# Group normalisation, eight-head self-attention and output projection with a residual

A Trainium2 kernel in raw Bass, and a series of changes to it. Each change is traced through the code, then its result is given.

The kernel runs 64 iterations, one per pair of heads, each with two steps x and eight key-tile slots s. In every slot Tensor forms logits, Scalar takes the exponential into p_f and its fp16 part p_h, Vector or Pool makes the remainder p_l, and Tensor accumulates both into the three banks of o_ps two slots later. Listed units (projections, row maxima, transposes, group statistics) run between these products; each takes one of three fill banks by its unit number, with fill_ready counted by Tensor and fill_free by Vector. Sync streams weights and activations, and xs, xn_h and xn_l prepare the next batch while the current one runs. All order between engines comes from semaphores such as pv_done, ph_done, r_done and o_low_done.

## The inputs

The reference program's inputs, by name, type and shape:

~~~text
x: float32 [16, 512, 32, 32]
L0_conv_gn_scale: float32 [512]
L0_conv_gn_bias: float32 [512]
L0_conv_w_qkv: float32 [1536, 512]
L0_conv_b_qkv: float32 [1536]
L0_conv_w_proj: float32 [512, 512]
L0_conv_b_proj: float32 [512]
~~~

## The kernel

This version passes the check below. Parts that the changes do not touch are left out, as marked.

~~~python
from contextlib import ExitStack
import concourse.bass as bass
from concourse import mybir
F32 = mybir.dt.float32
F32R = mybir.dt.float32r
F16 = mybir.dt.float16
ALU = mybir.AluOpType
ACT = mybir.ActivationFunctionType
AX = mybir.AxisListType
B, C, T = 16, 512, 1024
HEADS, DH = 8, 64
GROUPS, EPS = 32, 1e-5
P = 128
KT = C // P
PAIRS = HEADS // 2
ITERS = B * PAIRS
NS = T // P
HALF = 512
QK_SCALE = float(DH) ** -0.25
XN_MAX = 128.0
V_RANGE = 32768.0
P_SHIFT = 4 * 0.6931471805599453
VW = 2 * DH + 2
OT_BANK = 3
PL_ON_DVE = (0, 1, 7)
def slots_of(i_static, x, tail, prep, xprep):
    y = 1 - x
    slots = [[] for _ in range(NS)]
    if prep:
        slots[0] += [("qk", y, 0)]
        slots[1] += [("qk", y, 1)]
        for k in range(4):
            slots[3 + k] += [("max", y, tt, u) for tt in (2 * k, 2 * k + 1) for u in (0, 1)]
        slots[7] += [("m", y)]
    if x == 0:
        if xprep:
            slots[1] += [("mean",)]
        slots[2] += [("vt", 1)]
        if xprep:
            slots[3] += [("var",)]
        if tail:
            slots[3] += [("ot", 0)]
            slots[4] += [("ot", 1)]
            slots[6] += [("proj", 0)]
            slots[7] += [("proj", 1), ("proj", 2), ("proj", 3)]
    else:
        if tail:
            slots[0] += [("proj", 4)]
            slots[1] += [("proj", 5)]
        if prep:
            slots[2] += [("v", 0)]
            slots[3] += [("v", 1)]
            slots[4] += [("vt", 0)]
        if tail:
            slots[5] += [("proj", 6)]
            slots[6] += [("proj", 7)]
    return slots
class Part:
    def __init__(self, base, first, last, tail, prep, xprep, steps=(0, 1)):
        self.base, self.first, self.last = base, first, last
        self.tail, self.prep, self.xprep, self.steps = tail, prep, xprep, steps
# ... lines 62 to 73 left out
    def number(self, i, u, x):
        return self.base + (i - self.first) * self.per + self.index[u, x]
    def start(self, i):
        return self.base + (i - self.first) * self.per
    def bank(self, u, x):
        return (self.base + self.index[u, x]) % 3
def parts_after(base):
    parts = []
    def add(first, last, **k):
        parts.append(Part(parts[-1].end if parts else base, first, last, **k))
    add(-1, -1, tail=False, prep=True, xprep=False, steps=(1,))
    add(0, 0, tail=False, prep=True, xprep=True)
    add(1, ITERS - PAIRS - 1, tail=True, prep=True, xprep=True)
    for i in range(ITERS - PAIRS, ITERS - 1):
        add(i, i, tail=True, prep=True, xprep=False)
    add(ITERS - 1, ITERS - 1, tail=True, prep=False, xprep=False)
    return parts
def attention_block(nc, x_in, gn_scale, gn_bias, w_qkv, b_qkv, w_proj, b_proj,
                    ident_in, group_in, mask_in, out, w_dram):
    ctx = ExitStack()
    def sb(name, shape, dt=F32):
        return ctx.enter_context(nc.sbuf_tensor(name, shape, dt))
    def sem(name):
        return ctx.enter_context(nc.semaphore(name))
    with ctx:
# ... lines 99 to 142 left out
        logits = ctx.enter_context(nc.psum_tensor("logits", [P, T], F32))
        o_ps = ctx.enter_context(nc.psum_tensor("o_ps", [P, 3 * HALF], F32))
        fill = [ctx.enter_context(nc.psum_tensor(f"fill{k}", [P, HALF], F32)) for k in range(3)]
# ... lines 146 to 191 left out
        NQK, NV, NP = HEADS, PAIRS, KT
        NW = NQK + NV + NP
        def w_rows(n):
            if n < NQK:
                r = n * 3 * DH
                return [(w_qkv[r:r + P, :], b_qkv[r:r + P], 0, P)]
            if n < NQK + NV:
                return [(w_qkv[r:r + DH, :], b_qkv[r:r + DH], x * DH, DH)
                        for x in range(2) for r in [(2 * (n - NQK) + x) * 3 * DH + 2 * DH]]
            r = (n - NQK - NV) * P
            return [(w_proj[r:r + P, :], b_proj[r:r + P], 0, P)]
        def w_loads(n):
            return len(w_rows(n))
# ... lines 205 to 215 left out
        def for_parts(eng, body):
            for part in parts:
                if part.first == part.last:
                    body(part, part.first)
                else:
                    with eng.Fori(part.first, part.last + 1) as i:
                        body(part, i)
        def wait(eng, s, value):
            if isinstance(value, int) and value <= 0:
                return
            eng.wait_ge(s, value)
        def o_tile(tt, a, b):
            at = (tt // OT_BANK) * HALF + (tt % OT_BANK) * VW
            return o_ps[:, at + a:at + b]
        def o_tiles(a, b):
            return o_ps[:, :].rearrange("p (g w) -> p g w", g=3)[:, :, 0:OT_BANK * VW] \
                .rearrange("p g (t w) -> p g t w", t=OT_BANK)[:, :, :, a:b]
        def nine(t):
            return t[:, :].rearrange("p (g t d) -> p g t d", g=3, t=OT_BANK)
        def v_cols(x, a, b):
            return v_t[x][:, :].rearrange("p (s w) -> p s w", s=NS)[:, :, a:b]
        def xn_at(t, batch, j, a, n):
            return t[:, bass.ds((batch % 2) * (KT * T) + j * T + a, n)]
        def wait_low(eng, n, s):
            k, s4 = (n, s - 4) if s >= 4 else (n - 1, s + 4)
            on_dve = s4 in PL_ON_DVE
            same = [t for t in range(NS) if (t in PL_ON_DVE) == on_dve]
            count = k * len(same) + same.index(s4) + 1
            wait(eng, pl_dve if on_dve else pl_pool, count)
        def wait_low_of(eng, n, s):
            on_dve = s in PL_ON_DVE
            same = [t for t in range(NS) if (t in PL_ON_DVE) == on_dve]
            eng.wait_ge(pl_dve if on_dve else pl_pool, n * len(same) + same.index(s) + 1)
        def wait_apart(eng, s, value):
            if isinstance(value, int):
                return wait(eng, s, value)
            value = eng.to_reg(value)
            eng.wait_ge(const_set, 6 + CONST_DVE)
            eng.wait_ge(s, value)
        block = ctx.enter_context(nc.Block())
        @block.sync
        def _(eng):
            eng.dma_start(ident[:, :], ident_in).then_inc(const_loaded, 16)
            eng.dma_start(group_mean[:, :], group_in).then_inc(const_loaded, 16)
            eng.dma_start(own_tile[:, :], mask_in).then_inc(const_loaded, 16)
            eng.dma_start(gamma, gn_scale.rearrange("(a n) -> a n", a=1).to_broadcast([P, C])).then_inc(const_loaded, 16)
            eng.dma_start(beta, gn_bias.rearrange("(a n) -> a n", a=1).to_broadcast([P, C])).then_inc(const_loaded, 16)
            for n in range(NW):
                for _, bias, p0, k in w_rows(n):
                    eng.dma_start(b_cols[p0:p0 + k, n:n + 1], bias.rearrange("(p a) -> p a", a=1))\
                        .then_inc(const_loaded, 16)
            for n in range(NW):
                if n >= 2:
                    eng.wait_ge(fill_ready, number_of["wt", n - 2] + 1)
                for src, _, p0, k in w_rows(n):
                    eng.dma_start(raw[n % 2][p0:p0 + k, :], src).then_inc(w_loaded[n % 2], 16)
# ... lines 272 to 276 left out
            for j in range(1, KT):
                eng.wait_ge(xn_lo, j)
                eng.dma_start(xs[:, :], x_in[0, j * P:(j + 1) * P, :]).then_inc(xs_in, 16)
            for k in range(2):
                eng.wait_ge(w_stored[k], 16 * NW)
            eng.dma_start(w_qk[0][:, :].bitcast(F32), w_dram[0, :, 0, :]).then_inc(wqk_in[0], 16)
            eng.dma_start(w_v[:, :].bitcast(F32), w_dram[0, :, 2, :]).then_inc(wv_in, 16)
            def loads(part, i, closes=False):
                if part.xprep:
                    wait(eng, xn_lo, KT + i)
                    eng.dma_start(xs[:, :], x_in[i // PAIRS + 1, bass.ds((i % PAIRS) * P, P), :])\
                        .then_inc(xs_in, 16)
                if part.tail:
                    wait(eng, at_hi, 2 * (i - 1) + 1)
                    eng.dma_start(w_p[:, :].bitcast(F32), w_dram[(i - 1) % PAIRS, :, 3, :]).then_inc(wp_in, 16)
                if i_max(part) < ITERS - 1:
                    wait(eng, qk_hi, 4 * (2 * i + 1) + 4)
                    eng.dma_start(w_qk[1][:, :].bitcast(F32), w_dram[(i + 1) % PAIRS, :, 1, :]).then_inc(wqk_in[1], 16)
                if i_max(part) < ITERS - 2:
                    wait(eng, qk_hi, 4 * (2 * i + 2) + 4)
                    eng.dma_start(w_qk[0][:, :].bitcast(F32), w_dram[(i + 2) % PAIRS, :, 0, :]).then_inc(wqk_in[0], 16)
                    wait(eng, vt_hi, 2 * (i + 1) + 1)
                    eng.dma_start(w_v[:, :].bitcast(F32), w_dram[(i + 2) % PAIRS, :, 2, :]).then_inc(wv_in, 16)
                if closes:
                    finish_batch(part, i)
            def i_max(part):
                return part.last
            def finish_batch(part, i):
                b = i // PAIRS
                for o in range(KT):
                    u = ("proj", 2 * o + 1)
                    eng.wait_ge(fill_free, part.number(i, u, 0 if o < 2 else 1) + 1)
                    eng.dma_start(out[b - 1, o * P:(o + 1) * P, :], acc[:, o * T:(o + 1) * T])\
                        .then_inc(acc_out, 16)
                for o in range(KT):
                    eng.wait_ge(acc_out, 16 * KT * b)
                    eng.dma_start(acc[:, o * T:(o + 1) * T], x_in[b, o * P:(o + 1) * P, :])\
                        .then_inc(acc_in, 16)
# ... lines 315 to 327 left out
            for o in range(KT):
                eng.wait_ge(fill_free, epilogue + 2 + 2 * o + 2)
                eng.dma_start(out[B - 1, o * P:(o + 1) * P, :], acc[:, o * T:(o + 1) * T])\
                    .then_inc(acc_out, 16)
            eng.wait_ge(acc_out, 16 * KT * B)
        @block.gpsimd
        def _(eng):
# ... lines 335 to 340 left out
            def inverse_std(n, number):
                eng.wait_ge(fill_free, number + 1)
                wait(eng, y_done, n)
                eng.tensor_tensor(rstd[:, :], var_eps[:, :], minus_half[:, :], ALU.pow)\
                    .then_inc(rstd_done, 1)
            def norm_tile(n, batch, j):
                eng.wait_ge(xn_hi, n + 1)
                eng.tensor_tensor(xn_at(xn_l, batch, j, 0, T), xs[:, :],
                                  xn_at(xn_h, batch, j, 0, T).bitcast(F32), ALU.subtract)\
                    .then_inc(xn_lo, 1)
            eng.wait_ge(const_set, 6 + CONST_DVE)
            for j in range(KT):
                inverse_std(j, number_of["var", j])
                norm_tile(j, 0, j)
            def low_parts(i, x, s):
                g = (2 * i + x) * NS + s
                eng.wait_ge(ph_done, g + 1)
                wait(eng, pv_done, g - 3)
                r = (s % 4) * T
                eng.tensor_tensor(p_l[:, r:r + T], p_f[:, r:r + T], p_h[:, r:r + T], ALU.subtract)\
                    .then_inc(pl_pool, 1)
            def body(part, i):
                if part.first < 0:
                    return
                for x in range(2):
                    for s in range(NS):
                        if s not in PL_ON_DVE:
                            low_parts(i, x, s)
                        if x == 0 and s == 3 and part.xprep:
                            inverse_std(i + KT, part.number(i, ("var",), 0))
                        if x == 0 and s == 5 and part.xprep:
                            norm_tile(i + KT, i // PAIRS + 1, i % PAIRS)
            for_parts(eng, body)
        @block.scalar
        def _(eng):
            eng.wait_ge(const_set, 6 + CONST_DVE)
            for n in range(NW):
                u = number_of["wt", n]
                eng.wait_ge(fill_ready, u + 1)
                if n >= 2:
                    eng.wait_ge(w_stored[n % 2], 32 * (n // 2))
                ps = fill[u % 3]
                if n < NQK:
# ... lines 384 to 386 left out
                else:
# ... lines 388 to 390 left out
                    if o >= 1:
                        eng.wait_ge(fill_ready, number_of["pb", o - 1] + 1)
                    eng.activation(wt_f, ps[:, :], ACT.Copy).then_inc(wt_raw, 1)
                    for k in range(KT):
                        a = eng.activation(st_h[n % 2][:, k * P:(k + 1) * P], ps[:, k * P:(k + 1) * P],
                                           ACT.Copy, scale=v_inv[:, k:k + 1])
                    a.then_inc(wt_hi, 1)
                wait(eng, wt_hi, n + 1)
                wait(eng, fill_free, u + 1)
                for part, st in enumerate((st_h, st_l)):
                    if n < NQK:
# ... lines 402 to 411 left out
            def norm_tile(n, batch, j):
                wait_apart(eng, y_done, n + 1)
                eng.activation(xn_at(xn_h, batch, j, 0, T), xs[:, :], ACT.Copy).then_inc(xn_hi, 1)
            for j in range(KT):
                norm_tile(j, 0, j)
            def body(part, i):
                att = part.first >= 0
                for x in part.steps:
                    y = 1 - x
                    n = 2 * i + x
                    for s in range(NS):
                        g = n * NS + s
                        r = (s % 4) * T
                        if att:
                            eng.wait_ge(logits_ready, g + 1)
                            wait(eng, exp_done, g - 3)
                            wait(eng, ph_done, g - 3)
                            wait_low(eng, n, s)
                            eng.activation(p_f[:, r:r + T], logits[:, :], ACT.Exp, bias=p_shift[:, :])\
                                .then_inc(exp_done, 1)
                            eng.wait_ge(exp_done, g + 1)
                            wait(eng, pv_done, g - 3)
                            eng.activation(p_h[:, r:r + T], p_f[:, r:r + T], ACT.Copy).then_inc(ph_done, 1)
                        if s == 1 and (att and not (x == 0 and part.first == 0)):
                            eng.wait_ge(pv_done, n * NS)
                            wait(eng, o_sum_done, n - 1)
                            eng.wait_ge(r_done, n)
                            eng.activation(nine(o_low), o_tiles(DH + 1, 2 * DH + 1), ACT.Copy)\
                                .then_inc(o_low_done, 1)
                        for u in part.slots[x][s]:
                            ps = fill[part.bank(u, x)]
                            if u[0] in ("qk", "vt", "ot"):
                                wait_apart(eng, fill_ready, part.number(i, u, x) + 1)
                            if u[0] == "qk":
                                h, c = u[1], u[2] * HALF
                                head = (n + 1) % HEADS
                                for dst, lo, hi in ((a_q[h], 0, DH), (a_k[h], DH, P)):
                                    eng.activation(dst[lo:hi, c:c + HALF], ps[lo:hi, :], ACT.Identity,
                                                   bias=qk_bias[lo:hi, bass.ds(head, 1)])\
                                        .then_inc(qk_hi, 1)
                            elif u[0] == "vt":
                                eng.activation(v_cols(u[1], 0, DH),
                                               ps[:, :].rearrange("p (s d) -> p s d", s=NS), ACT.Copy)\
                                    .then_inc(vt_hi, 1)
                            elif u[0] == "ot":
                                c = u[1] * HALF
                                eng.activation(at_h[:, c:c + HALF], ps[:, :], ACT.Copy).then_inc(at_hi, 1)
                        if s == 1 and part.slots[x][1] and ("qk", y, 1) in part.slots[x][1]:
                            eng.wait_ge(qk_hi, 4 * (n + 1) + 4)
                            eng.dma_start(a_k[y][0:DH, :].bitcast(F32), a_k[y][DH:P, :].bitcast(F32)).then_inc(dup_k[y], 16)
                            eng.dma_start(b_q[y][0:DH, :].bitcast(F32), a_q[y][0:DH, :].bitcast(F32)).then_inc(dup_q[y], 16)
                        if x == 0 and s == 5 and part.xprep:
                            norm_tile(i + KT, i // PAIRS + 1, i % PAIRS)
            for_parts(eng, body)
            last = 2 * ITERS
            eng.wait_ge(pv_done, last * NS)
            eng.wait_ge(o_sum_done, last - 1)
            eng.wait_ge(r_done, last)
            eng.activation(nine(o_low), o_tiles(DH + 1, 2 * DH + 1), ACT.Copy).then_inc(o_low_done, 1)
            for h in range(2):
                u = epilogue + h
                eng.wait_ge(fill_ready, u + 1)
                eng.activation(at_h[:, h * HALF:(h + 1) * HALF], fill[u % 3][:, :], ACT.Copy)\
                    .then_inc(at_hi, 1)
        @block.vector
        def _(eng):
            eng.memset(o_ps[:, :], 1.0).then_inc(const_set, 1)
            eng.wait_ge(const_set, 6 + 1)
            for x in range(2):
                for u in range(2):
# ... lines 482 to 485 left out
            def step(a):
                nonlocal count
                count += 1
                a.then_inc(w_steps, 1)
                eng.wait_ge(w_steps, count)
            seen = [0, 0]
            for n in range(NW):
# ... lines 493 to 495 left out
                if n < NQK + NV:
                    if n >= 2:
                        eng.wait_ge(fill_ready, number_of["wt", n - 2] + 1)
                    step(eng.tensor_tensor_reduce(out=waste, in0=w, in1=beta, scale=1.0, scalar=0.0,
                                                  op0=ALU.mult, op1=ALU.add, accum_out=dots[:, n:n + 1]))
# ... lines 501 to 505 left out
                    else:
# ... lines 507 to 515 left out
                        eng.tensor_scalar(scaled[n % 2], scaled[n % 2], v_scl[:, p:p + 1],
                                          None, ALU.mult).then_inc(w_scaled, 1)
                u = number_of["wt", n]
                ps = fill[u % 3]
# ... lines 520 to 540 left out
            def stats(n):
                eng.wait_ge(xs_in, 16 * (n + 1))
                for h in range(2):
                    a = eng.bn_stats(bn[:, 6 * h:6 * h + 6], xs[:, h * HALF:(h + 1) * HALF])
                a.then_inc(bn_done, 1)
                wait_apart(eng, bn_done, 2 * n + 1)
                eng.bn_aggr(mv[:, :], bn[:, :]).then_inc(bn_done, 1)
            def mean_unit(n, number, bank):
                eng.wait_ge(fill_ready, number + 1)
                eng.tensor_copy(g_mean[:, :], fill[bank][:, 0:1]).then_inc(fill_free, 1)
                eng.wait_ge(fill_free, number + 1)
                eng.tensor_tensor(dev[:, :], mv[:, 0:1], g_mean[:, :], ALU.subtract).then_inc(x_steps, 1)
                eng.wait_ge(x_steps, 3 * n + 1)
                eng.tensor_tensor(var_in[:, :], dev[:, :], dev[:, :], ALU.mult).then_inc(x_steps, 1)
                eng.wait_ge(x_steps, 3 * n + 2)
                eng.tensor_tensor(var_in[:, :], var_in[:, :], mv[:, 1:2], ALU.add).then_inc(x_steps, 1)
            def var_unit(n, number, bank):
                eng.wait_ge(fill_ready, number + 1)
                eng.tensor_scalar(var_eps[:, :], fill[bank][:, 0:1], EPS, None, ALU.add)\
                    .then_inc(fill_free, 1)
            def normalise(n):
                eng.wait_ge(rstd_done, n + 1)
                eng.tensor_scalar(xs[:, :], xs[:, :], g_mean[:, 0:1], rstd[:, 0:1],
                                  ALU.subtract, ALU.mult).then_inc(y_done, 1)
# ... lines 565 to 569 left out
            def low_parts(n, s):
                g = n * NS + s
                eng.wait_ge(ph_done, g + 1)
                wait(eng, pv_done, g - 3)
                r = (s % 4) * T
                eng.tensor_tensor(p_l[:, r:r + T], p_f[:, r:r + T], p_h[:, r:r + T], ALU.subtract)\
                    .then_inc(pl_dve, 1)
            def output(n):
                eng.wait_ge(pv_done, (n + 1) * NS)
                wait(eng, o_n_done, n)
                eng.reciprocal(r_sum[:, :].rearrange("p (g t a) -> p g t a", g=3, a=1),
                               o_tiles(DH, DH + 1)).then_inc(r_done, 1)
                eng.wait_ge(o_low_done, n + 1)
                eng.tensor_tensor(nine(o_sum), o_tiles(0, DH), nine(o_low), ALU.add)\
                    .then_inc(o_sum_done, 1)
            def normed(n, x):
                eng.wait_ge(o_sum_done, n + 1)
                eng.wait_ge(r_done, n + 1)
                dst = o_n[:, :].rearrange("p (t c) -> p t c", t=NS)[:, :, x * DH:(x + 1) * DH]
                src = o_sum[:, 0:NS * DH].rearrange("p (t d) -> p t d", t=NS)
                rs = r_sum[:, 0:NS].rearrange("p (t a) -> p t a", a=1).to_broadcast([P, NS, DH])
                eng.tensor_tensor(dst, src, rs, ALU.mult).then_inc(o_n_done, 1)
            def attention_sum(u, number, bank, part, i, b):
                o, h = u[1] // 2, u[1] % 2
                eng.wait_ge(fill_ready, number + 1)
                if u[1] == 0:
                    eng.wait_ge(acc_in, 16 * KT * (b + 1))
                c = o * T + h * HALF
                p = (i - 1) % PAIRS
                eng.scalar_tensor_tensor(acc[:, c:c + HALF], fill[bank][:, :],
                                         p_bias[:, bass.ds(p * KT + o, 1)], acc[:, c:c + HALF],
                                         ALU.add, ALU.add).then_inc(fill_free, 1)
            def unit(part, i, x, u):
                n = 2 * i + x
                number, bank = part.number(i, u, x), part.bank(u, x)
                ps = fill[bank]
                if u[0] == "qk":
                    h, half = u[1], u[2]
                    c = half * HALF
                    head = (n + 1) % HEADS
                    eng.wait_ge(qk_hi, 4 * (n + 1) + 2 * half + 1)
                    eng.scalar_tensor_tensor(a_q[h][DH:P, c:c + HALF], ps[0:DH, :],
                                             qk_bias[0:DH, bass.ds(head, 1)],
                                             a_q[h][0:DH, c:c + HALF].bitcast(F32), ALU.add, ALU.subtract)
                    eng.wait_ge(qk_hi, 4 * (n + 1) + 2 * half + 2)
                    eng.scalar_tensor_tensor(b_k[h][0:DH, c:c + HALF], ps[DH:P, :],
                                             qk_bias[DH:P, bass.ds(head, 1)],
                                             a_k[h][DH:P, c:c + HALF].bitcast(F32), ALU.add, ALU.subtract)\
                        .then_inc(fill_free, 1)
                elif u[0] == "max":
                    _, h, tt, half = u
                    eng.wait_ge(fill_ready, number + 1)
                    if (tt, half) == (0, 0):
                        wait(eng, neg_done, n + 1)
                    eng.tensor_reduce(row_max[:, 2 * tt + half:2 * tt + half + 1], ps[:, :], AX.X, ALU.max)\
                        .then_inc(fill_free, 1)
                    if (tt, half) == (NS - 1, 1):
                        eng.wait_ge(fill_free, number + 1)
                        eng.tensor_reduce(neg_max[:, :], row_max[:, :].rearrange("p (t h) -> p t h", h=2),
                                          AX.X, ALU.max, negate=True).then_inc(neg_done, 1)
                elif u[0] == "m":
                    h = u[1]
                    eng.wait_ge(fill_ready, number + 1)
                    src = ps[0:NS, 0:P].rearrange("j (a c) -> j a c", a=1).to_broadcast([NS, NS, P])
                    eng.tensor_tensor(b_q[h][DH:DH + NS, :].rearrange("j (a c) -> j a c", a=NS), src,
                                      own_tile[:, :].rearrange("j (a c) -> j a c", a=NS), ALU.mult)\
                        .then_inc(fill_free, 1)
                elif u[0] == "v":
                    eng.wait_ge(fill_ready, number + 1)
                    eng.tensor_copy(v_f[:, u[1] * HALF:(u[1] + 1) * HALF], ps[:, :]).then_inc(fill_free, 1)
                elif u[0] == "vt":
                    h = u[1]
                    eng.wait_ge(vt_hi, n + 2 if x == 0 else n + 2)
                    eng.tensor_tensor(v_cols(h, DH + 1, 2 * DH + 1),
                                      ps[:, :].rearrange("p (s d) -> p s d", s=NS),
                                      v_cols(h, 0, DH), ALU.subtract).then_inc(fill_free, 1)
                elif u[0] == "ot":
                    c = u[1] * HALF
                    eng.wait_ge(at_hi, 2 * (i - 1) + u[1] + 1)
                    eng.tensor_tensor(at_l[:, c:c + HALF], ps[:, :], at_h[:, c:c + HALF].bitcast(F32),
                                      ALU.subtract).then_inc(fill_free, 1)
                elif u[0] == "proj":
                    attention_sum(u, number, bank, part, i, (i - 1) // PAIRS)
                elif u[0] == "mean":
                    mean_unit(i + KT, number, bank)
                elif u[0] == "var":
                    var_unit(i + KT, number, bank)
            def body(part, i):
                att = part.first >= 0
                for x in part.steps:
                    n = 2 * i + x
                    for s in range(NS):
                        prev = NS - 1 if s == 0 else s - 1
                        first_step = part.first == 0 and x == 0
                        if att and prev in PL_ON_DVE and not (s == 0 and first_step):
                            low_parts(n - 1 if s == 0 else n, prev)
                        if x == 0 and s == 0 and part.xprep:
                            stats(i + KT)
                        if s == 1 and att and not first_step:
                            output(n - 1)
                            normed(n - 1, 1 - x)
                        for u in part.slots[x][s]:
                            unit(part, i, x, u)
                        if x == 0 and s == 4 and part.xprep:
                            normalise(i + KT)
            for_parts(eng, body)
            last = 2 * ITERS
            if NS - 1 in PL_ON_DVE:
                low_parts(last - 1, NS - 1)
            output(last - 1)
            normed(last - 1, 1)
            for h in range(2):
                u = epilogue + h
                c = h * HALF
                eng.wait_ge(at_hi, 2 * (ITERS - 1) + h + 1)
                eng.tensor_tensor(at_l[:, c:c + HALF], fill[u % 3][:, :], at_h[:, c:c + HALF].bitcast(F32),
                                  ALU.subtract).then_inc(fill_free, 1)
            for k in range(2 * KT):
                u = epilogue + 2 + k
                attention_sum(("proj", k), u, u % 3, None, ITERS, B - 1)
        @block.tensor
        def _(eng):
            def bank_free(number):
                wait(eng, fill_free, number - 2)
            eng.wait_ge(const_loaded, 16 * (5 + NW + NV))
            eng.wait_ge(const_set, 6 + CONST_DVE)
            for n in range(NW):
# ... lines 697 to 704 left out
                for k in range(KT):
                    a = eng.transpose(fill[u % 3][:, k * P:(k + 1) * P], src[:, k * P:(k + 1) * P],
                                      ident[:, :])
                a.then_inc(fill_ready, 1)
                if n >= NQK + NV:
                    o = n - NQK - NV
# ... lines 711 to 714 left out
                    for k in range(KT):
                        a = eng.matmul(fill[u % 3][:, 0:1], wt_f[:, k * P:(k + 1) * P],
                                       v_bias[:, k:k + 1], start=k == 0, stop=k == KT - 1)
                    a.then_inc(fill_ready, 1)
            def mean_unit(n, number, bank):
                bank_free(number)
                eng.wait_ge(bn_done, 2 * n + 2)
                eng.matmul(fill[bank][:, 0:1], group_mean[:, :], mv[:, 0:1], start=True, stop=True)\
                    .then_inc(fill_ready, 1)
            def var_unit(n, number, bank):
                bank_free(number)
                eng.wait_ge(x_steps, 3 * n + 3)
                eng.matmul(fill[bank][:, 0:1], group_mean[:, :], var_in[:, :], start=True, stop=True)\
                    .then_inc(fill_ready, 1)
            for j in range(KT):
                mean_unit(j, number_of["mean", j], number_of["mean", j] % 3)
                var_unit(j, number_of["var", j], number_of["var", j] % 3)
            def project(ps, w, batch, half):
                products = [(k, wp, xp) for k in range(KT) for wp, xp in ((0, xn_h), (0, xn_l), (1, xn_h))]
                for m, (k, wp, xp) in enumerate(products):
                    c = wp * C + k * P
                    a = eng.matmul(ps[:, :], w[:, c:c + P], xn_at(xp, batch, k, half * HALF, HALF),
                                   start=m == 0, stop=m == len(products) - 1)
                return a
            def out_product(u, bank):
                o, h = u[1] // 2, u[1] % 2
                c = h * HALF
                for m, (wp, ap) in enumerate(((0, at_h), (0, at_l), (1, at_h))):
                    a = eng.matmul(fill[bank][:, :], w_p[:, wp * C + o * P:wp * C + (o + 1) * P],
                                   ap[:, c:c + HALF], start=m == 0, stop=m == 2)
                a.then_inc(fill_ready, 1)
            def turn_output(u, bank):
                for k in range(4):
                    tt = 4 * u[1] + k
                    a = eng.transpose(fill[bank][:, k * P:(k + 1) * P], o_n[:, tt * P:(tt + 1) * P],
                                      ident[:, :])
                a.then_inc(fill_ready, 1)
            def unit(part, i, x, u):
                number, bank = part.number(i, u, x), part.bank(u, x)
                n = 2 * i + x
                ps = fill[bank]
                if u[0] == "mean":
                    return mean_unit(i + KT, number, bank)
                if u[0] == "var":
                    return var_unit(i + KT, number, bank)
                after = {("vt", 0): ("v", 1), ("max", u[1], 0, 0): ("qk", u[1], 1),
                         ("proj", 0): ("ot", 1)}.get(u)
                due = part.index[u, x] - 2
                if after is not None:
                    due = max(due, part.index[after, x] + 1)
                (wait_apart if u[0] == "vt" else wait)(eng, fill_free, part.start(i) + due)
                if u[0] == "qk":
                    y, half = u[1], u[2]
                    pair = i + x
                    if half == 0:
                        eng.wait_ge(wqk_in[y], 16 * (pair + 1))
                        if y == 0:
                            eng.wait_ge(xn_lo, KT * (pair // PAIRS) + KT)
                    project(ps, w_qk[y], pair // PAIRS, half).then_inc(fill_ready, 1)
                elif u[0] == "v":
                    pair = i + 1
                    if u[1] == 0:
                        eng.wait_ge(wv_in, 16 * (pair + 1))
                    project(ps, w_v, pair // PAIRS, u[1]).then_inc(fill_ready, 1)
                elif u[0] == "vt":
                    h = u[1]
                    r = h * DH
                    for s in range(NS):
                        a = eng.transpose(ps[:, s * DH:(s + 1) * DH], v_f[r:r + DH, s * P:(s + 1) * P],
                                          ident[r:r + DH, r:r + DH])
                    a.then_inc(fill_ready, 1)
                elif u[0] == "max":
                    _, y, tt, half = u
                    if (tt, half) == (0, 0):
                        eng.wait_ge(dup_k[y], 16 * (i + x + 1))
                    eng.matmul(ps[:, :], a_q[y][:, tt * P:(tt + 1) * P],
                               a_k[y][:, half * HALF:(half + 1) * HALF], start=True, stop=True)\
                        .then_inc(fill_ready, 1)
                elif u[0] == "m":
                    eng.wait_ge(neg_done, n + 2)
                    eng.transpose(ps[0:NS, 0:P], neg_max[:, :], ident[:, :]).then_inc(fill_ready, 1)
                elif u[0] == "ot":
                    if u[1] == 0:
                        eng.wait_ge(o_n_done, 2 * i)
                    turn_output(u, bank)
                elif u[0] == "proj":
                    if u[1] == 0:
                        eng.wait_ge(wp_in, 16 * i)
                    out_product(u, bank)
            def scores(part, i, x, s):
                n = 2 * i + x
                g = n * NS + s
                if s == 0:
                    if x == 1:
                        eng.wait_ge(fill_free, part.number(i, ("m", 1), 0) + 1)
                    else:
                        eng.wait_ge(fill_free, part.start(i))
                    eng.wait_ge(dup_q[x], 16 * (i + 1))
                wait(eng, exp_done, g)
                for h in range(2):
                    c = h * HALF
                    eng.matmul(logits[:, c:c + HALF], a_k[x][:, s * P:(s + 1) * P], a_q[x][:, c:c + HALF],
                               start=True, stop=False)
                    a = eng.matmul(logits[:, c:c + HALF], b_k[x][0:DH + NS, s * P:(s + 1) * P],
                                   b_q[x][0:DH + NS, c:c + HALF], start=False, stop=True)
                a.then_inc(logits_ready, 1)
            def values(n, x, s, first, end):
                g = n * NS + s
                if first == 0:
                    if s == 0:
                        wait(eng, o_sum_done, n)
                    wait_low_of(eng, n, s)
                r = (s % 4) * T
                v = v_t[x]
                for tt in range(first, end):
                    c = r + tt * P
                    eng.matmul(o_tile(tt, 0, 2 * DH + 1), p_h[:, c:c + P], v[:, s * VW:s * VW + 2 * DH + 1],
                               start=s == 0 and tt % OT_BANK == 0, stop=False, skip_group_check=True)
                    a = eng.matmul(o_tile(tt, 0, DH + 1), p_l[:, c:c + P], v[:, s * VW:s * VW + DH + 1],
                                   start=False, stop=s == NS - 1, skip_group_check=True)
                if end == NS:
                    a.then_inc(pv_done, 1)
            def body(part, i):
                att = part.first >= 0
                for x in part.steps:
                    n = 2 * i + x
                    for s in range(NS):
                        units = list(part.slots[x][s])
                        def fillers(k):
                            for _ in range(min(k, len(units))):
                                unit(part, i, x, units.pop(0))
                        if not att:
                            fillers(len(units))
                            continue
                        pn, px, ps = (n, x, s - 2) if s >= 2 else (n - 1, 1 - x, NS - 2 + s)
                        has_values = not (part.first == 0 and x == 0 and s < 2)
                        spread = len(units) >= 4
                        if s == 0 and has_values:
                            values(pn, px, ps, 0, NS)
                        if spread and s != NS - 1:
                            fillers(1)
                        scores(part, i, x, s)
                        fillers(1 if spread else len(units))
                        if s and has_values:
                            for k in range(0, NS, 4):
                                values(pn, px, ps, k, k + 4)
                                fillers(1)
                        fillers(len(units))
            for_parts(eng, body)
            last = 2 * ITERS
            values(last - 1, 1, NS - 2, 0, NS)
            values(last - 1, 1, NS - 1, 0, NS)
            eng.wait_ge(o_n_done, last)
            for h in range(2):
                bank_free(epilogue + h)
                turn_output(("ot", h), (epilogue + h) % 3)
            eng.wait_ge(wp_in, 16 * ITERS)
            eng.wait_ge(fill_free, epilogue + 2)
            for k in range(2 * KT):
                u = epilogue + 2 + k
                bank_free(u)
                out_product(("proj", k), u % 3)
CONST_DVE = 1 + 4
_LOADS = [1] * HEADS + [2] * PAIRS + [1] * KT
W_SEEN = [16 * sum(_LOADS[m] for m in range(n % 2, n + 1, 2)) for n in range(len(_LOADS))]
W_STEPS = 2 * HEADS + 6 * PAIRS - 0
def kernel(x, L0_conv_gn_scale, L0_conv_gn_bias, L0_conv_w_qkv, L0_conv_b_qkv, L0_conv_w_proj,
# ... lines 882 to 903 left out
    args = [nc.dram_tensor(k, a.shape, F32, kind="ExternalInput").ap() for k, a in arrays.items()]
    out = nc.dram_tensor("out", (B, C, T), F32, kind="ExternalOutput").ap()
    w_dram = nc.dram_tensor("w_dram", (PAIRS, P, 4, 2 * C), F32, kind="Internal").ap()
# ... lines 907 to 910 left out
~~~

## The check

Each version is built for the chip and then run in the instruction-level simulator with its race detector on. The run must end, and the outputs must be finite and agree with the reference within bounds. A version can fail by a data race (a PSUM bank conflict among them), a semaphore race, a deadlock, NaN or inf, wrong values, a read of memory that it has not written, or a refusal by the build. The simulator fills memory that was never written with NaN and refuses most reads of bytes that still belong to an earlier tile.

## Change 1, to the kernel above

~~~diff
--- before.py
+++ after.py
@@ -22,7 +22,7 @@
 P_SHIFT = 4 * 0.6931471805599453
 VW = 2 * DH + 2
 OT_BANK = 3
-PL_ON_DVE = (0, 1, 7)
+PL_ON_DVE = (2, 7)
 def slots_of(i_static, x, tail, prep, xprep):
     y = 1 - x
     slots = [[] for _ in range(NS)]
@@ -35,9 +35,8 @@
     if x == 0:
         if xprep:
             slots[1] += [("mean",)]
+            slots[2] += [("var",)]
         slots[2] += [("vt", 1)]
-        if xprep:
-            slots[3] += [("var",)]
         if tail:
             slots[3] += [("ot", 0)]
             slots[4] += [("ot", 1)]
@@ -366,9 +365,9 @@
                     for s in range(NS):
                         if s not in PL_ON_DVE:
                             low_parts(i, x, s)
-                        if x == 0 and s == 3 and part.xprep:
+                        if x == 0 and s == 2 and part.xprep:
                             inverse_std(i + KT, part.number(i, ("var",), 0))
-                        if x == 0 and s == 5 and part.xprep:
+                        if x == 0 and s == 4 and part.xprep:
                             norm_tile(i + KT, i // PAIRS + 1, i % PAIRS)
             for_parts(eng, body)
         @block.scalar
@@ -460,7 +459,7 @@
                             eng.wait_ge(qk_hi, 4 * (n + 1) + 4)
                             eng.dma_start(a_k[y][0:DH, :].bitcast(F32), a_k[y][DH:P, :].bitcast(F32)).then_inc(dup_k[y], 16)
                             eng.dma_start(b_q[y][0:DH, :].bitcast(F32), a_q[y][0:DH, :].bitcast(F32)).then_inc(dup_q[y], 16)
-                        if x == 0 and s == 5 and part.xprep:
+                        if x == 0 and s == 4 and part.xprep:
                             norm_tile(i + KT, i // PAIRS + 1, i % PAIRS)
             for_parts(eng, body)
             last = 2 * ITERS
@@ -670,7 +669,7 @@
                             normed(n - 1, 1 - x)
                         for u in part.slots[x][s]:
                             unit(part, i, x, u)
-                        if x == 0 and s == 4 and part.xprep:
+                        if x == 0 and s == 3 and part.xprep:
                             normalise(i + KT)
             for_parts(eng, body)
             last = 2 * ITERS
@@ -818,52 +817,37 @@
                     a = eng.matmul(logits[:, c:c + HALF], b_k[x][0:DH + NS, s * P:(s + 1) * P],
                                    b_q[x][0:DH + NS, c:c + HALF], start=False, stop=True)
                 a.then_inc(logits_ready, 1)
-            def values(n, x, s, first, end):
+            def values(n, x, s):
                 g = n * NS + s
-                if first == 0:
-                    if s == 0:
-                        wait(eng, o_sum_done, n)
-                    wait_low_of(eng, n, s)
+                if s == 0:
+                    wait(eng, o_sum_done, n)
+                wait_low_of(eng, n, s)
                 r = (s % 4) * T
                 v = v_t[x]
-                for tt in range(first, end):
+                for tt in range(NS):
                     c = r + tt * P
                     eng.matmul(o_tile(tt, 0, 2 * DH + 1), p_h[:, c:c + P], v[:, s * VW:s * VW + 2 * DH + 1],
                                start=s == 0 and tt % OT_BANK == 0, stop=False, skip_group_check=True)
                     a = eng.matmul(o_tile(tt, 0, DH + 1), p_l[:, c:c + P], v[:, s * VW:s * VW + DH + 1],
                                    start=False, stop=s == NS - 1, skip_group_check=True)
-                if end == NS:
-                    a.then_inc(pv_done, 1)
+                a.then_inc(pv_done, 1)
             def body(part, i):
                 att = part.first >= 0
                 for x in part.steps:
                     n = 2 * i + x
                     for s in range(NS):
-                        units = list(part.slots[x][s])
-                        def fillers(k):
-                            for _ in range(min(k, len(units))):
-                                unit(part, i, x, units.pop(0))
-                        if not att:
-                            fillers(len(units))
-                            continue
-                        pn, px, ps = (n, x, s - 2) if s >= 2 else (n - 1, 1 - x, NS - 2 + s)
-                        has_values = not (part.first == 0 and x == 0 and s < 2)
-                        spread = len(units) >= 4
-                        if s == 0 and has_values:
-                            values(pn, px, ps, 0, NS)
-                        if spread and s != NS - 1:
-                            fillers(1)
-                        scores(part, i, x, s)
-                        fillers(1 if spread else len(units))
-                        if s and has_values:
-                            for k in range(0, NS, 4):
-                                values(pn, px, ps, k, k + 4)
-                                fillers(1)
-                        fillers(len(units))
+                        if att:
+                            scores(part, i, x, s)
+                            if s < 2 and not (part.first == 0 and x == 0):
+                                values(n - 1, 1 - x, NS - 2 + s)
+                        for u in part.slots[x][s]:
+                            unit(part, i, x, u)
+                        if att and s >= 2:
+                            values(n, x, s - 2)
             for_parts(eng, body)
             last = 2 * ITERS
-            values(last - 1, 1, NS - 2, 0, NS)
-            values(last - 1, 1, NS - 1, 0, NS)
+            values(last - 1, 1, NS - 2)
+            values(last - 1, 1, NS - 1)
             eng.wait_ge(o_n_done, last)
             for h in range(2):
                 bank_free(epilogue + h)
~~~

The change reassigns which p_l parts the Vector engine makes, moves var, inverse_std, normalise and norm_tile one slot earlier, and issues whole values calls instead of interleaving them with the slot's units. Two things are to be checked: whether every wait in the new Tensor order is met by work that does not queue behind it, and whether the pl_dve and pl_pool counts name the right p_l parts.

In slots 0 and 1 Tensor issues `scores`, then `values(n - 1, 1 - x, NS - 2 + s)`, then the units; from slot 2 on, `values(n, x, s - 2)` comes last. Tile 7 of the previous step is thus issued before the units of slot 1, and it is what Scalar's o_low copy and Vector's `output` need for `pv_done` n * 8. `values` of tile 0 waits for `o_sum_done` n, which that `output` gives at the head of Vector's slot 1. The var unit waits for the x_steps of mean, a unit of slot 1. Vector's var in slot 2 releases `inverse_std` at s == 2, that releases `normalise` at s == 3, and y_done releases `norm_tile` at s == 4. Every link uses Tensor work already issued.

With `(2, 7)` Vector makes tile 2 at slot 3 and tile 7 at the next slot 0 or after the loop, so pl_dve reaches 2n + 1 and 2n + 2. Pool makes tiles 0, 1, 3, 4, 5, 6 as 6n + 1 to 6n + 6. `k * len(same) + same.index(s4) + 1` and its twin in `wait_low_of` give those numbers.

Verdict: it passes the check.

Result: the version passed the check.

## Change 2, on top of change 1

~~~diff
--- before.py
+++ after.py
@@ -756,12 +756,10 @@
                     return mean_unit(i + KT, number, bank)
                 if u[0] == "var":
                     return var_unit(i + KT, number, bank)
-                after = {("vt", 0): ("v", 1), ("max", u[1], 0, 0): ("qk", u[1], 1),
-                         ("proj", 0): ("ot", 1)}.get(u)
-                due = part.index[u, x] - 2
-                if after is not None:
-                    due = max(due, part.index[after, x] + 1)
-                (wait_apart if u[0] == "vt" else wait)(eng, fill_free, part.start(i) + due)
+                if u[0] == "vt":
+                    wait_apart(eng, fill_free, number - 2)
+                else:
+                    bank_free(number)
                 if u[0] == "qk":
                     y, half = u[1], u[2]
                     pair = i + x
~~~

The change replaces the computed due value in Tensor's unit with a wait for number - 2 on fill_free, and drops the after table. Two things are to be checked: whether ("proj", 0) reads at_h and at_l only after the ot units have written them in every part, and whether ("max", y, 0, 0) reads a_q only after the qk units have written the columns it uses.

`bank_free(number)` waits for `fill_free` number - 2. Only Vector increments it, once per unit in list order, so units through number - 3 are finished. `scores` looks up `part.number(i, ("m", 1), 0)` in every attention part, so the x == 0 list always has the qk, max and m units. Eight max units of slots 5 and 6 stand between `("ot", 1)` and `("proj", 0)`, which puts ot 1 at number - 9. Vector's ot waits for Scalar's `at_hi` before writing at_l, so at_h and at_l are both complete.

From `("qk", y, 1)` to `("max", y, 0, 0)` the distance is 4 with mean, var and vt 1 between, 3 with proj 5 and v 0, and 2 with only vt 1 or v 0. At distance 2, qk 1 may be unfinished but `("qk", y, 0)`, at number - 3, is done. This max reads a_q columns 0 to 127; qk 0 writes 0 to 511. Columns from 512 are first read at tt = 4, eight max units later. For a_k, dup_k follows all four `qk_hi` copies. vt 0 stands five units after v 1.

Verdict: it passes the check.

Result: the version passed the check.

## Change 3, on top of change 2

~~~diff
--- before.py
+++ after.py
@@ -248,7 +248,7 @@
         def wait_apart(eng, s, value):
             if isinstance(value, int):
                 return wait(eng, s, value)
-            value = eng.to_reg(value)
+            value = eng.snap(value)
             eng.wait_ge(const_set, 6 + CONST_DVE)
             eng.wait_ge(s, value)
         block = ctx.enter_context(nc.Block())
@@ -776,6 +776,8 @@
                 elif u[0] == "vt":
                     h = u[1]
                     r = h * DH
+                    if h == 0:
+                        wait_apart(eng, fill_free, part.number(i, ("v", 1), 1) + 1)
                     for s in range(NS):
                         a = eng.transpose(ps[:, s * DH:(s + 1) * DH], v_f[r:r + DH, s * P:(s + 1) * P],
                                           ident[r:r + DH, r:r + DH])
@@ -783,6 +785,7 @@
                 elif u[0] == "max":
                     _, y, tt, half = u
                     if (tt, half) == (0, 0):
+                        eng.wait_ge(fill_free, part.number(i, ("qk", y, 1), x) + 1)
                         eng.wait_ge(dup_k[y], 16 * (i + x + 1))
                     eng.matmul(ps[:, :], a_q[y][:, tt * P:(tt + 1) * P],
                                a_k[y][:, half * HALF:(half + 1) * HALF], start=True, stop=True)\
@@ -797,6 +800,7 @@
                 elif u[0] == "proj":
                     if u[1] == 0:
                         eng.wait_ge(wp_in, 16 * i)
+                        eng.wait_ge(fill_free, part.number(i, ("ot", 1), 0) + 1)
                     out_product(u, bank)
             def scores(part, i, x, s):
                 n = 2 * i + x
~~~

The change makes wait_apart use eng.snap in place of eng.to_reg, and adds explicit fill_free waits before ("vt", 0), the first max and ("proj", 0). Two things are to be checked: whether the value snapped in wait_apart is the current iteration's and fits the engine's registers, and whether each added fill_free wait is met by Vector work that needs no later Tensor instruction.

In a looped part each `wait_apart` call receives an expression in the loop's `i`, such as `part.number(i, u, x) + 1`, written inside the body, so `snap` takes the value of the current trip. The only use is `eng.wait_ge(s, value)` two lines below; no value is kept, so one is live at a time. Parts of a single trip pass an int and take the `wait` branch. The const_set wait between was already passed at the head of Tensor's and Scalar's streams.

`("vt", 0)` asks for v 1, five units back, and `("proj", 0)` for ot 1, nine back, with eight max units between. The wait for number - 2 already covers both. The first max asks for more only where vt 1 or v 0 alone separates it from qk 1. Vector does qk 1 in slot 1, after `output(n - 1)` and Scalar's two `qk_hi` copies, which follow the o_low copy. That copy needs tile 7 of step n - 1. Tensor issues this `values` call and qk 1 in slot 1, two slots ahead of the max, so no later Tensor instruction is needed.

Verdict: it passes the check.

Result: the version passed the check.

## Change 4, to the kernel above

~~~diff
--- before.py
+++ after.py
@@ -670,7 +670,7 @@
                             normed(n - 1, 1 - x)
                         for u in part.slots[x][s]:
                             unit(part, i, x, u)
-                        if x == 0 and s == 4 and part.xprep:
+                        if x == 0 and s == 3 and part.xprep:
                             normalise(i + KT)
             for_parts(eng, body)
             last = 2 * ITERS
~~~

The change moves the Vector engine's normalise call from the end of slot 3's successor, s == 4, to s == 3, leaving var, inverse_std and norm_tile where they are. Two things are to be checked: whether rstd_done can reach n + 1 without Vector work queued behind normalise, and whether xs is overwritten only after stats has read it and g_mean and rstd belong to the same tile.

In slot 3 Vector's list is four max units, var, then ot 0 where there is a tail, and `normalise` follows all of them. It waits for `rstd_done` n + 1, which Pool gives in `inverse_std` at s == 3. Pool needs `fill_free` of var, incremented earlier in the same Vector slot, `y_done` n from the previous normalise, and its own tile 3 before that. Tile 3 needs Scalar's `ph_done`, hence `scores` of slot 3, whose waits reach back to the exponential of slot 2. The `values` of tile 1 issued in slot 3 needs the p_l that Vector made at the head of slot 2. Nothing in the chain comes from Vector after normalise.

`stats(i + KT)` runs at s == 0 on the same queue, and `bn_aggr` waits for the `bn_stats` reads of xs, so xs is rewritten after they finish. `mean_unit(i + KT)` sets g_mean in slot 1, and rstd comes from the var of the same trip. All carry n = i + KT. Scalar's `norm_tile` at s == 5 still waits for `y_done` n + 1, and Sync reloads xs only after xn_lo.

Verdict: it passes the check.

Result: the version passed the check.

## Change 5, on top of change 2

~~~diff
--- before.py
+++ after.py
@@ -434,7 +434,6 @@
                         if s == 1 and (att and not (x == 0 and part.first == 0)):
                             eng.wait_ge(pv_done, n * NS)
                             wait(eng, o_sum_done, n - 1)
-                            eng.wait_ge(r_done, n)
                             eng.activation(nine(o_low), o_tiles(DH + 1, 2 * DH + 1), ACT.Copy)\
                                 .then_inc(o_low_done, 1)
                         for u in part.slots[x][s]:
@@ -465,7 +464,6 @@
             last = 2 * ITERS
             eng.wait_ge(pv_done, last * NS)
             eng.wait_ge(o_sum_done, last - 1)
-            eng.wait_ge(r_done, last)
             eng.activation(nine(o_low), o_tiles(DH + 1, 2 * DH + 1), ACT.Copy).then_inc(o_low_done, 1)
             for h in range(2):
                 u = epilogue + h
@@ -776,6 +774,8 @@
                 elif u[0] == "vt":
                     h = u[1]
                     r = h * DH
+                    if h == 0:
+                        wait_apart(eng, fill_free, part.number(i, ("v", 1), 1) + 1)
                     for s in range(NS):
                         a = eng.transpose(ps[:, s * DH:(s + 1) * DH], v_f[r:r + DH, s * P:(s + 1) * P],
                                           ident[r:r + DH, r:r + DH])
@@ -783,6 +783,7 @@
                 elif u[0] == "max":
                     _, y, tt, half = u
                     if (tt, half) == (0, 0):
+                        eng.wait_ge(fill_free, part.number(i, ("qk", y, 1), x) + 1)
                         eng.wait_ge(dup_k[y], 16 * (i + x + 1))
                     eng.matmul(ps[:, :], a_q[y][:, tt * P:(tt + 1) * P],
                                a_k[y][:, half * HALF:(half + 1) * HALF], start=True, stop=True)\
@@ -797,6 +798,7 @@
                 elif u[0] == "proj":
                     if u[1] == 0:
                         eng.wait_ge(wp_in, 16 * i)
+                        eng.wait_ge(fill_free, part.number(i, ("ot", 1), 0) + 1)
                     out_product(u, bank)
             def scores(part, i, x, s):
                 n = 2 * i + x
~~~

The change removes both of the Scalar engine's r_done waits before the o_low copy and adds fill_free waits before ("vt", 0), the first max and ("proj", 0). Two things are to be checked: whether the o_low copy and the Vector reciprocal may read the o_ps banks without that order, and whether each added fill_free wait names a unit that Vector finishes without later Tensor work.

The reciprocal in `output` reads `o_tiles(DH, DH + 1)`, column 64 of nine tiles; the o_low copy reads columns 65 to 128 of the same tiles. With `OT_BANK = 3`, each 512-column bank of o_ps holds three tiles, so both instructions touch the same three banks on all 128 partitions. At n = 1, slot 1, Scalar waits for `pv_done` 8, and its o_sum_done value is 0, which `wait` skips. Vector waits for `pv_done` 8 too, and its o_n_done value is 0. Tile 7 of step 0 releases both. Only o_sum, after the reciprocal, waits for o_low_done.

The Trainium skill's page "PSUM — Partial Sum Buffer" states that two engines reading one bank and quadrant collide, even at disjoint columns. The two reads are a race in the first step that has an o_low copy. The copy after the loop lost the same wait and is a second fault, reached 63 iterations later.

The added waits are sound: vt 0 follows v 1 by five units, proj 0 follows ot 1 by nine, and qk 1 is finished from Tensor's slot 1 work.

Verdict: it fails with a data race.

Result: the version failed with a data race.

~~~text
PsumBankConflict: PSUM bank conflict (core 0): Activation READ(o_ps) and the earlier DVE READ(o_ps) both use PSUM bank 2, partitions 0-31, and nothing orders them: the earlier instruction is DVE instruction #199 and engine Activation is only synchronized with DVE instructions through #196. Two engines may not access one 2048-byte PSUM bank within the same 32-partition quadrant at the same time, reads included and whether or not their bytes overlap (here partitions 0-127 on DVE and 0-127 on Activation): the bank is one single-ported RAM per partition and the hardware does not arbitrate. On trn2 the NEFF runs to completion and NRT reports TRAINIUM_NC_ERROR_TYPE_PSUM_COLLISION (NRT_EXEC_COMPLETED_WITH_ERR, code 1004), a colliding read can return corrupted data and a colliding Activation or DVE write is mostly dropped; measured for every pairing of a PE write, an Activation read or write and a DVE read or write in one block, clean across quadrants and across banks. Order the two with a semaphore wait, or put them on different banks. (neuron-cc's scheduler fences such pairs, in a pass concourse does not run; Tile serializes the accesses to each PSUM bank.)
[cut]
~~~

## Change 6, to the kernel above

~~~diff
--- before.py
+++ after.py
@@ -832,8 +832,7 @@
                                start=s == 0 and tt % OT_BANK == 0, stop=False, skip_group_check=True)
                     a = eng.matmul(o_tile(tt, 0, DH + 1), p_l[:, c:c + P], v[:, s * VW:s * VW + DH + 1],
                                    start=False, stop=s == NS - 1, skip_group_check=True)
-                if end == NS:
-                    a.then_inc(pv_done, 1)
+                a.then_inc(pv_done, 1)
             def body(part, i):
                 att = part.first >= 0
                 for x in part.steps:
~~~

The change makes values increment pv_done at the end of every call, where it did so only when end equalled NS. Two things are to be checked: whether pv_done advances by exactly one for each key tile g, as the waits before p_h and p_l are rewritten assume, and whether pv_done reaches (n + 1) * NS only when o_ps is complete for output.

In slots 1 to 7 `body` calls `values(pn, px, ps, k, k + 4)` twice for a key tile; at slot 0 it calls `values` once. With the increment unconditional, pv_done gains two per tile in seven slots of eight, so it no longer counts tiles. The four-part ring of p_h and p_l still holds. Scalar's work on tile g waits for `logits_ready` g + 1, `scores` of g is issued after all of `values` of g - 4, and the Trainium skill's page "PSUM — Partial Sum Buffer" states that matmuls complete in program order.

Step 0 takes tiles 0 to 3 in slots 2 to 5 and so brings pv_done to 8 with four tiles missing. At x == 1, slot 1, `output(0)` waits for `pv_done` 8, already met. `low_parts(1, 0)` and the qk unit of slot 0 put Vector behind Tensor's slot 0 work only. Tile 7 of step 0 is issued in Tensor's slot 1, and its matmuls write o_ps, column 64 included. Vector's reciprocal reads those banks with nothing ordering it after these writes: a race, and on the chip a bank collision.

Verdict: it fails with a data race.

Result: the version failed with a data race.

~~~text
PsumBankConflict: PSUM bank conflict (core 0): DVE READ(o_ps) and the earlier PE WRITE(o_ps) both use PSUM bank 2, partitions 0-31, and nothing orders them: the earlier instruction is PE instruction #394 and engine DVE is only synchronized with PE instructions through #372. Two engines may not access one 2048-byte PSUM bank within the same 32-partition quadrant at the same time, reads included and whether or not their bytes overlap (here partitions 0-127 on PE and 0-127 on DVE): the bank is one single-ported RAM per partition and the hardware does not arbitrate. On trn2 the NEFF runs to completion and NRT reports TRAINIUM_NC_ERROR_TYPE_PSUM_COLLISION (NRT_EXEC_COMPLETED_WITH_ERR, code 1004), a colliding read can return corrupted data and a colliding Activation or DVE write is mostly dropped; measured for every pairing of a PE write, an Activation read or write and a DVE read or write in one block, clean across quadrants and across banks. Order the two with a semaphore wait, or put them on different banks. (neuron-cc's scheduler fences such pairs, in a pass concourse does not run; Tile serializes the accesses to each PSUM bank.)
[cut]
~~~

## Change 7, on top of change 2

~~~diff
--- before.py
+++ after.py
@@ -248,7 +248,7 @@
         def wait_apart(eng, s, value):
             if isinstance(value, int):
                 return wait(eng, s, value)
-            value = eng.to_reg(value)
+            value = eng.snap(value)
             eng.wait_ge(const_set, 6 + CONST_DVE)
             eng.wait_ge(s, value)
         block = ctx.enter_context(nc.Block())
@@ -465,7 +465,6 @@
             last = 2 * ITERS
             eng.wait_ge(pv_done, last * NS)
             eng.wait_ge(o_sum_done, last - 1)
-            eng.wait_ge(r_done, last)
             eng.activation(nine(o_low), o_tiles(DH + 1, 2 * DH + 1), ACT.Copy).then_inc(o_low_done, 1)
             for h in range(2):
                 u = epilogue + h
@@ -776,6 +775,8 @@
                 elif u[0] == "vt":
                     h = u[1]
                     r = h * DH
+                    if h == 0:
+                        wait_apart(eng, fill_free, part.number(i, ("v", 1), 1) + 1)
                     for s in range(NS):
                         a = eng.transpose(ps[:, s * DH:(s + 1) * DH], v_f[r:r + DH, s * P:(s + 1) * P],
                                           ident[r:r + DH, r:r + DH])
@@ -783,6 +784,7 @@
                 elif u[0] == "max":
                     _, y, tt, half = u
                     if (tt, half) == (0, 0):
+                        eng.wait_ge(fill_free, part.number(i, ("qk", y, 1), x) + 1)
                         eng.wait_ge(dup_k[y], 16 * (i + x + 1))
                     eng.matmul(ps[:, :], a_q[y][:, tt * P:(tt + 1) * P],
                                a_k[y][:, half * HALF:(half + 1) * HALF], start=True, stop=True)\
~~~

The change makes wait_apart use eng.snap, removes the Scalar engine's final r_done wait, and adds fill_free waits before ("vt", 0) and the first max. Two things are to be checked: whether the last o_low copy and the last reciprocal may read o_ps without that order, and whether ("proj", 0) reads at_h and at_l only after the ot units have written them.

After the loop Scalar waits for `pv_done` `last * NS` = 1024 and `o_sum_done` 127, then copies columns 65 to 128 of each o_ps tile. Vector's `output(last - 1)` waits for `pv_done` 1024 and `o_n_done` 127, then takes the reciprocal of column 64 of the same tiles. `o_sum_done` 127 comes from `output(126)` and `o_n_done` 127 from `normed(126)`, both in slot 1 of step 127. The increment from the final `values(last - 1, 1, NS - 1)` therefore releases both engines. The reciprocal waits for no o_low_done; only o_sum behind it does. The loop keeps `eng.wait_ge(r_done, n)`, so earlier steps stay ordered, and the last pair does not. The Trainium skill's page "PSUM — Partial Sum Buffer" counts two engines' reads of one bank and quadrant as a collision.

`("proj", 0)` waits for number - 2, and eight max units put ot 1 at number - 9, so at_h and at_l are written. The epilogue has `eng.wait_ge(fill_free, epilogue + 2)` after its two ot units. That place holds; the two unordered reads of o_ps are the race.

Verdict: it fails with a data race.

Result: the version failed with a data race.

~~~text
PsumBankConflict: PSUM bank conflict (core 0): DVE READ(o_ps) and the earlier Activation READ(o_ps) both use PSUM bank 2, partitions 0-31, and nothing orders them: the earlier instruction is Activation instruction #3326 and engine DVE is only synchronized with Activation instructions through #3325. Two engines may not access one 2048-byte PSUM bank within the same 32-partition quadrant at the same time, reads included and whether or not their bytes overlap (here partitions 0-127 on Activation and 0-127 on DVE): the bank is one single-ported RAM per partition and the hardware does not arbitrate. On trn2 the NEFF runs to completion and NRT reports TRAINIUM_NC_ERROR_TYPE_PSUM_COLLISION (NRT_EXEC_COMPLETED_WITH_ERR, code 1004), a colliding read can return corrupted data and a colliding Activation or DVE write is mostly dropped; measured for every pairing of a PE write, an Activation read or write and a DVE read or write in one block, clean across quadrants and across banks. Order the two with a semaphore wait, or put them on different banks. (neuron-cc's scheduler fences such pairs, in a pass concourse does not run; Tile serializes the accesses to each PSUM bank.)
[cut]
~~~
